# A change to a kernel

A Trainium2 kernel in raw Bass. Each change is traced through the code before it is run; then its result is given, and at the end why.

## The inputs

The reference program's inputs, by name, type and shape:

~~~text
L0_attn_x: float32 [4, 1024, 256]
L0_attn_W_xproj: float32 [130, 256]
L0_attn_dt_bias: float32 [2]
L0_attn_A_log: float32 [2]
L0_attn_D: float32 [2]
L0_ffn_w1: float32 [256, 1024]
L0_ffn_b1: float32 [1024]
L0_ffn_w2: float32 [1024, 256]
L0_ffn_b2: float32 [256]
L1_attn_Wqkv: float32 [256, 768]
L1_attn_bqkv: float32 [768]
L1_attn_Wout: float32 [256, 256]
L1_attn_bout: float32 [256]
L1_attn_omega: float32 [2, 16, 16, 32]
L1_attn_quad_nodes: float32 [2]
L1_attn_quad_weights: float32 [2]
L1_ffn_router_w: float32 [8, 256]
L1_ffn_expert_bias: float32 [8]
L1_ffn_w1: float32 [8, 512, 256]
L1_ffn_w3: float32 [8, 512, 256]
L1_ffn_w2: float32 [8, 256, 512]
L1_ffn_sw1: float32 [2, 512, 256]
L1_ffn_sw3: float32 [2, 512, 256]
L1_ffn_sw2: float32 [2, 256, 512]
~~~

## The kernel

This version passes the check below. Parts that the changes do not touch are left out, as marked.

~~~python
from contextlib import ExitStack
import numpy as np
import concourse.bass as bass
from concourse import mybir
F32 = mybir.dt.float32
I32 = mybir.dt.int32
ALU = mybir.AluOpType
ACT = mybir.ActivationFunctionType
AX = mybir.AxisListType
P = 128
BATCH, SEQ, D = 4, 1024, 256
KD = D // P
# ... lines 13 to 23 left out
EXPERTS, SHARED, TOPK, HID = 8, 2, 2, 512
HM = HID // P
F32R = mybir.dt.float32r
WCOLS = 2 * KD * HID + HM * D
# ... lines 28 to 31 left out
GROUPS = (TILES * P * TOPK - EXPERTS) // SLOT + EXPERTS
# ... lines 33 to 35 left out
XW = D + 4
# ... lines 37 to 57 left out
def rsqrt(chain, v, r, t, ti, ready=None):
# ... lines 59 to 61 left out
    for n in range(3):
# ... lines 63 to 65 left out
        if n == 2 and ready is not None:
# ... lines 67 to 102 left out
QKT_AT = XTS_AT + 2 * KD * TOK * 4
# ... lines 104 to 119 left out
class Ahead:
    def __init__(self, nc, ctx, base):
# ... lines 122 to 130 left out
        self.stage = [at("stage0", [P, 2, 2, TOK], XR_AT, F32R), at("stage1", [P, 2, 2, TOK], RAW_AT, F32R)]
# ... lines 132 to 138 left out
        self.xr = at("xr", [P, 2, BATCH, XW], XR_AT)
# ... lines 140 to 149 left out
class Routed:
    def __init__(self, nc, ctx, ahead):
# ... lines 152 to 155 left out
        self.xr = nc.alloc_sbuf_tensor_at("e_xr", [P, 2, SLOT // P, XW], F32, offset=ahead.base + ROUTED_XR_AT)
# ... lines 157 to 161 left out
def stack_pair(sp, ahead, t):
    g = t % QUAD
    for n, part in enumerate((0, 0, 1)):
        sp.dma_start(ahead.fs[t // QUAD][n * MF:(n + 1) * MF, g].bitcast(F32), ahead.stage[t // QUAD][g * MF:(g + 1) * MF, part].bitcast(F32)).then_inc(ahead.stacked[t], 16)
# ... lines 166 to 175 left out
def phase_mixer(nc, x, xt, w, per_head, masks, w1, b1, w2, b2, later, ident, x2, xg, zeros_done, arow, drow,
# ... lines 177 to 182 left out
    with ExitStack() as ctx:
# ... lines 184 to 220 left out
        xr = at("xr", [P, 2, BATCH, D], QKT_AT)
# ... lines 222 to 228 left out
        after = at("after", [P, NB * P], SQ_AT)
# ... lines 230 to 240 left out
        G, T = (1, 3), (2, 0)
# ... lines 242 to 292 left out
        def _(sp):
# ... lines 294 to 315 left out
            sp.dma_start(xr[:, 0], x[0]).then_inc(xr_in[0], 16)
# ... lines 317 to 328 left out
            sp.dma_start(xr[:, 1], x[1]).then_inc(xr_in[1], 16)
# ... lines 330 to 333 left out
            def body(i, k):
                more = has_ssd(i) and (not isinstance(i, int) or i + 2 < STEPS)
                if more:
# ... lines 337 to 342 left out
                    sp.dma_start(xr[:, k], x[i + 2]).then_inc(xr_in[k], 16)
# ... lines 344 to 403 left out
        def _(pe):
# ... lines 405 to 417 left out
            def rows_of(i, k):
# ... lines 419 to 424 left out
                for b in range(BATCH):
                    for hd in range(HEADS0):
                        cols = slice(hd * HEADDIM0, (hd + 1) * HEADDIM0)
                        pe.matmul(ps[:, Y + b // HALF, (b % HALF) * D + hd * HEADDIM0:(b % HALF) * D + (hd + 1) * HEADDIM0],
                                  mt[:, b * HEADS0 + hd, :], xr[:, k, b, cols], start=b % HALF == 0 and hd == 0, stop=False, skip_group_check=True)
# ... lines 430 to 435 left out
            def state_of(i, k):
                for hd in range(HEADS0):
                    for b in (0, 2, 1, 3):
                        hf = halves[b // HALF]
                        mm = pe.matmul(ps[hf, ST, (b % HALF) * D + hd * HEADDIM0:(b % HALF) * D + (hd + 1) * HEADDIM0],
                                       bs[:, 2 * (b % HALF) + b // HALF, hd, :], xr[:, k, b, hd * HEADDIM0:(hd + 1) * HEADDIM0], start=True, stop=True, skip_group_check=True)
# ... lines 442 to 568 left out
        def _(act):
            act.dma_start(heads[:], per_head.partition_broadcast(P)).then_inc(s["heads_in"], 16)
            for dst, src in ((ids[:], ident), (tri[:], masks[0]), (strict[:], masks[1]), (ones[:], masks[2])):
                act.dma_start(dst, src).then_inc(s["masks_in"], 16)
            act.dma_start(after[:], later).then_inc(s["later_in"], 16)
            for dst, src in ((b1s[:], b1), (b2s[:], b2.partition_broadcast(P))):
                act.dma_start(dst, src).then_inc(s["bias_in"], 16)
# ... lines 576 to 675 left out
        def _(ve):
# ... lines 677 to 758 left out
            def mixed(i, k):
                ve.wait_ge(s["y_done"], i + 1)
                wait(ve, "x1_ready", i)
                for half in range(2):
                    for hd in range(HEADS0):
                        bb, cols = slice(half * HALF, (half + 1) * HALF), slice(hd * HEADDIM0, (hd + 1) * HEADDIM0)
                        last = ve.scalar_tensor_tensor(zz[:, bb, cols], xr[:, k, bb, cols], dsk[:, hd:hd + 1],
# ... lines 766 to 915 left out
def phase_attention(nc, x2, x0_in, bout, masks, x3, routed_w, wlo, ps, ids, rows_out, x2_stored, x3_stored, early, x0, fc, ahead, shared_w):
    with ExitStack() as ctx:
# ... lines 918 to 923 left out
        xr = x0
        z = ahead.zz[:, BATCH:2 * BATCH]
        xts, fs, stage, stacked, nrm, nrmi, bq, qk, sq = ahead.xts, ahead.fs, ahead.stage, ahead.stacked, ahead.nrm, ahead.nrmi, ahead.bq, ahead.qk, ahead.sq
# ... lines 927 to 1034 left out
        def _(sp):
# ... lines 1036 to 1050 left out
            def body(i):
# ... lines 1052 to 1061 left out
                if is_step(i + 2) and (not isinstance(i, int) or i + 2 < STEPS):
                    sp.wait_ge(s["x_done"], x_index(i, "FT", 1) + 1)
                    sp.dma_start(xr[:], x2[i + 2]).then_inc(s["x_in"], 16)
# ... lines 1065 to 1069 left out
                if isinstance(i, int) and i == LAST:
# ... lines 1071 to 1073 left out
                    for n in range(2):
                        sp.dma_start(ahead.xr[:, n, :, 0:D], x3[n]).then_inc(ahead.x_in[n], 16)
# ... lines 1076 to 1173 left out
        def _(pe):
# ... lines 1175 to 1179 left out
            def x_step(i, name, a, n):
                step = step_of(i, name, a)
                xp = x_bank(i, name, a)
                before = {("FQ", 0): ("FT", 1), ("BC", 1): ("BO", 3), ("BW", 0): ("BC", 1)}.get((name, a))
                fresh = n - 1
                if before is not None:
# ... lines 1186 to 1189 left out
                if name == "FT":
# ... lines 1191 to 1195 left out
                    for b in range(BATCH):
                        mm = pe.transpose(ps[:, xp, b * P:(b + 1) * P], xr[:, b, a * P:(a + 1) * P], ids[:])
# ... lines 1198 to 1276 left out
            def turn_shared_rows():
                pe.wait_ge(ahead.x_in[0], 16)
                pe.wait_ge(s["clip_done"], PAIRS_ALL)
                for kd in range(KD):
                    for b in range(BATCH):
                        mm = pe.transpose(ps[:, FB + kd, b * P:(b + 1) * P], ahead.xr[:, 0, b, kd * P:(kd + 1) * P], ids[:])
                mm.then_inc(ahead.turned, 1)
            def body(i):
                for t in range(PAIRS):
                    x_steps(i, t, Z_)
                    if pair(i, t, 0) is not None:
                        features(i, t)
                    x_steps(i, t, A_)
                    if pair(i, t, 1) is not None:
# ... lines 1291 to 1293 left out
                    if pair(i, t, 2) is not None:
# ... lines 1295 to 1312 left out
        def high_of(name, a):
            return stage[a % KD][:, 0, a // KD, :] if name in ("FM", "FN") else {"FT": xts, "BC": ctxt}[name][:, 0, a, :]
        def low_of(name, a):
            return stage[a % KD][:, 1, a // KD, :] if name in ("FM", "FN") else {"FT": xts, "BC": ctxt}[name][:, 1, a, :]
        @block.scalar
        def _(act):
# ... lines 1319 to 1374 left out
            def body(i):
                for t in range(PAIRS):
                    x_high(i, t, Z_)
                    x_high(i, t, A_)
                    if pair(i, t, 0) is not None:
                        exponentials(*pair(i, t, 0))
                    if pair(i, t, 1) is not None:
                        key_rows(*pair(i, t, 1))
                    x_high(i, t, B_)
                    if pair(i, t, 2) is not None:
# ... lines 1385 to 1405 left out
        def _(ve):
            pre = Chain(ve, s["pre_own"], 0)
            def x_evac(i, t, point):
                for _, _, name, a, n, h in x_at(i, t, point):
                    step = step_of(i, name, a)
                    src = ps[:, x_bank(i, name, a), :]
                    if name in HI:
                        ve.wait_ge(s["x_hi"], h + 1)
                        ins = ve.tensor_tensor(low_of(name, a), src, high_of(name, a).bitcast(F32), ALU.subtract)
                    else:
                        ve.wait_ge(s["x_done"], n + 1)
                        if name == "FQ":
# ... lines 1418 to 1421 left out
                            ins = ve.tensor_tensor(qk[:, a, :], src, bq[:, 0:2 * D], ALU.add)
                        elif name in ("FU", "FV"):
                            if a == 0:
                                wait(ve, "va_ready", step)
                            ins = ve.tensor_tensor(vnext[:, 2 * a:2 * a + 2, :], src.rearrange("p (b n) -> p b n", b=2),
                                                   bq[:, 2 * D:].unsqueeze(1).to_broadcast([P, 2, D]), ALU.add)
                        elif name == "BO":
                            ch = Chain(ve, s["bo_own"], 2)
                            ch.turn(4 * step + a)
                            got = src.rearrange("p (n w) -> p n w", w=VP)
# ... lines 1432 to 1438 left out
                        else:
# ... lines 1440 to 1442 left out
                            ins = ve.tensor_tensor(z[:, 2 * a:2 * a + 2].rearrange("p b d -> p (b d)"), src,
# ... lines 1444 to 1525 left out
            def body(i):
# ... lines 1527 to 1529 left out
                if front:
                    norm.turn(i)
                for t in range(PAIRS):
                    x_evac(i, t, Z_)
                    if pair(i, t, 0) is not None:
                        clip(*pair(i, t, 0))
                    x_evac(i, t, A_)
                    if isinstance(i, int) and i == 0 and t == 1:
                        ve.wait_ge(s["weights_in"], WEIGHTS)
                        ve.wait_ge(s["cleared"], 1)
                    if pair(i, t, 1) is not None:
                        mask(*pair(i, t, 1))
                    if is_step(i - 2) and not last_rows(i) and t == 0:
                        rows.turn(i - 2)
                        rows.n = BATCH
                        row_moments(rows)
                    if is_step(i - 2) and not last_rows(i) and t == 1:
                        row_guess(rows)
                    if front and t == 3:
                        squares(norm, i + 1, 1)
                    if front and t == 4:
                        norm_newton(norm, False)
                    x_evac(i, t, B_)
                    if front and t == 2:
                        squares(norm, i + 1, 0)
                    if pair(i, t, 2) is not None:
                        new_state(*pair(i, t, 2))
                    x_evac(i, t, C_)
                    if front and t == 3:
                        norm_guess(norm)
                    if front and t == 4:
                        norm_newton(norm, False)
                        norm_newton(norm, True)
                        norm.end()
                    if isinstance(i, int) and i == 0:
                        previous_rows(t)
                    if back and t == 7 and not last_rows(i):
                        rows.turn(i - 1)
                        row_stats(rows, i)
                    if isinstance(i, int) and i == LAST and 6 <= t < 8:
                        shared_low(t - 6)
                    if last_rows(i) and t == 2:
                        row_chain(rows, i)
                    if last_rows(i) and t == 3:
                        high_shared_rows()
                        low_shared_rows()
            ve.memset(state[:], 0.0).then_inc(s["cleared"], 1)
            body(0)
            body(1)
            with ve.Fori(2, LAST) as i:
                body(i)
            body(LAST)
            body(STEPS)
def phase_shared(nc, x3, x3_stored, xs_stored, ps, ids, rows_out, sw, rw, rb, masks, xs, routed_w, wall, wall_in, pos, pay, tile_expert, tile_expert_f, zeros_done, xg, ahead, shared_hl, routed):
    E = EXPERTS
    with ExitStack() as ctx:
        def sb(name, shape, dt=F32):
            return ctx.enter_context(nc.sbuf_tensor("d_" + name, shape, dt))
        def sem(name):
            return ctx.enter_context(nc.semaphore("d_" + name))
        whl, tri, xr, xhl = ahead.whl, ahead.tri, ahead.xr, ahead.xhl
        fence = sb("fence", [P, (AFTER_XHL - WHL_AT) // 4])
        ones = nc.alloc_sbuf_tensor_at("d_ones", [P, P], F32, offset=ahead.base + ONES_AT)
        xts = sb("xts", [P, KD, TOK])
        act_h = sb("act_h", [P, 2, TOK])
        g = sb("g", [P, 2, TOK])
        ghl = sb("ghl", [P, 4, 2, TOK], F32R)
        z = rows_out
        names = ("consts_in", "iota_set", "xt_ready", "logits_done", "lg_ready",
                 "silu_done", "g_ready", "ghi_ready", "glo_ready", "g_used", "z_ready", "paid", "stage_in", "staged",
                 "last_ready", "last_out", "kept_out", "diff_ready", "ex_ready", "sel_ready", "sums_done", "sums_read", "routed", "own")
        s = {n: sem(n) for n in names}
        s["stored"] = xs_stored
        s["raw_hi"], s["raw_lo"], s["turned"], s["xhi_ready"], s["xlo_ready"], s["h_done"] = (
            ahead.raw_hi, ahead.raw_lo, ahead.turned, ahead.xhi_ready, ahead.xlo_ready, ahead.h_done)
        x_in, raw_in = ahead.x_in, ahead.raw_in
        rows_in = [sem(f"rows_in{n}") for n in range(2, STEPS)]
        scattered = [sem(f"scattered{k}") for k in range(2)]
        block = ctx.enter_context(nc.Block())
        NM = SHARED * HM
        PAIR = STEPS // 2
        LAST = STEPS - 1
        ROWS = 16 * BATCH * TOPK
        T, H, O = 0, 2, 6
        BIG = 3.0e38
        assert W3AT == CC and W2AT == 2 * CC
        whlf = whl[:].rearrange("p t e n -> p t (e n)")
        spare = lambda e, lo, n: wall[:, e, lo:lo + n]
        both = wall[:].rearrange("p e n -> p (e n)")
        rows = both[:, 4 * WCOLS:6 * WCOLS].rearrange("p (i b d) -> p i b d", b=BATCH, d=D)
        raw = ahead.raw[:]
        kept = both[:, 4 * WCOLS:6 * WCOLS].rearrange("p (i k n) -> p i k n", k=KD, n=TOK)
        stage = both[:, 6 * WCOLS:6 * WCOLS + 2 * BATCH * XW].rearrange("p (k b d) -> p k b d", k=2, b=BATCH)
        used = [0]
        def small(*shape):
            n = 1
            for d in shape:
                n *= d
            lo = used[0]
            used[0] += n
            assert used[0] <= WCOLS
            flat_ = wall[:, 3, lo:lo + n]
            if len(shape) == 1:
                return flat_
            if len(shape) == 2:
                return flat_.rearrange("p (a b) -> p a b", b=shape[1])
            return flat_.rearrange("p (a b c) -> p a b c", b=shape[1], c=shape[2])
        lg, cand, oh0, oh1, incl, tmp = (small(TILES, E) for _ in range(6))
        ohs = (oh0, oh1)
        m_ = small(2, TILES)
        idx, ex = small(TILES), small(TILES)
        tot, cum = small(E, TILES), small(E, TILES)
        cnt, cnti = small(6, E), small(E).bitcast(I32)
        te, tf = small(GROUPS + 1, E), small(GROUPS + 1)
        posf, prob = small(TOPK, TILES), small(TOPK, TILES)
        iota, ioti = small(E), small(E).bitcast(I32)
        gidx, gidxi = small(GROUPS + 1), small(GROUPS + 1).bitcast(I32)
        rowi = small(STEPS, BATCH).bitcast(I32)
        rws, rbs = small(KD, E), small(E)
        last_z = ahead.zz[:, BATCH:2 * BATCH]
        last_stats, last_small, last_smalli = small(BATCH, 6), small(6, BATCH), small(BATCH).bitcast(I32)
        def rows_of(n):
            return xr[:, n, :, 0:D] if n < 2 else rows[:, n - 2]
        def turned(n):
            return xts[:] if n < 2 else kept[:, n - 2]
        def first_weights(eng):
            eng.wait_ge(s["routed"], 1)
            eng.wait_ge(wall_in, 16 * EXPERTS)
            eng.wait_ge(s["kept_out"], 16 * SHARED)
            eng.wait_ge(s["g_used"], NM * (LAST - 1) + HM)
        @block.sync
        def _(sp):
            def load_rows(n):
                sp.dma_start(rows[:, n - 2], x3[n]).then_inc(rows_in[n - 2], 16)
            def load_expert(e):
                sp.dma_start(wall[:, e], routed_w[:, e]).then_inc(wall_in, 16)
            for dst, src in ((rws, rw), (rbs, rb.partition_broadcast(P)), (ones[:], masks[2])):
                sp.dma_start(dst, src).then_inc(s["consts_in"], 16)
            swf = sw.rearrange("p e n -> p (e n)")
            for n in range(2, STEPS - 2):
                if n + 1 < NCH:
                    sp.dma_start(raw[:, (n + 1) * CC:(n + 2) * CC], swf[:, (n + 1) * CC:(n + 2) * CC]).then_inc(raw_in[n + 1], 16)
                load_rows(n)
            sp.wait_ge(x3_stored, PRIMED + 16 * (STEPS - 1))
            load_rows(STEPS - 2)
            for e in range(3):
                load_expert(e)
            sp.wait_ge(s["last_out"], 1)
            sp.dma_start(x3[STEPS - 1], z[:]).then_inc(x3_stored, 16)
            sp.wait_ge(x3_stored, PRIMED + 16 * STEPS)
            load_rows(STEPS - 1)
            sp.wait_ge(s["raw_lo"], NCH)
            for n in range(2):
                sp.dma_start(stage[:, n, :, 0:D], x3[n]).then_inc(s["stage_in"], 16)
            load_expert(7)
            xgv = xg.rearrange("(n b p) d -> n p b d", p=P, b=SLOT // P)
            for i in range(LAST):
                k = i % 2
                if i == LAST - 1:
                    sp.wait_ge(x_in[LAST % 2], 16 * (LAST // 2 + 1))
                    sp.dma_start(xs[LAST], xr[:, LAST % 2, :, 0:D]).then_inc(s["stored"], 16)
                    sp.wait_ge(s["staged"], 2 * ROWS)
                    for kk in range(2):
                        sp.wait_ge(scattered[kk], ROWS * (PAIR - 1))
                    for kk in range(2):
                        sp.dma_start(routed.xr[:, kk], xgv[kk]).then_inc(routed.x_in[kk], 16)
                    sp.dma_start(routed.paid[:], xgv[:, :, :, D:XW].rearrange("n p b d -> p n b d")).then_inc(routed.paid_in, 16)
                sp.wait_ge(s["z_ready"], i + 1)
                sp.dma_start(xs[i], z[:]).then_inc(s["stored"], 16)
                if i + 2 < STEPS:
                    sp.dma_start(xr[:, k, :, 0:D], x3[i + 2]).then_inc(x_in[k], 16)
                if i == 1:
                    sp.wait_ge(s["xhi_ready"], i + 3)
                    sp.wait_ge(s["routed"], 1)
                    load_expert(3)
                if i == 2:
                    for e in range(SHARED):
                        sp.dma_start(shared_hl[:, e], whl[:, :, e].bitcast(F32)).then_inc(s["kept_out"], 16)
                if i == 3:
                    sp.wait_ge(s["xlo_ready"], i + 3)
                    load_expert(4)
                if i == 4:
                    sp.wait_ge(s["staged"], 2 * ROWS)
                    load_expert(6)
                if i == 5:
                    sp.wait_ge(s["xlo_ready"], LAST)
                    load_expert(5)
            sp.wait_ge(s["kept_out"], 16 * SHARED)
        @block.gpsimd
        def _(gp):
            gp.iota(ioti, [[1, E]], channel_multiplier=0).then_inc(s["iota_set"], 1)
            gp.iota(gidxi, [[SLOT, GROUPS + 1]], channel_multiplier=0).then_inc(s["iota_set"], 1)
            gp.iota(rowi, [[P, STEPS], [SEQ, BATCH]], channel_multiplier=1).then_inc(s["iota_set"], 1)
# ... lines 1723 to 1743 stand in the diff
            first_weights(gp)
            first_ = expert_of(gp, tile_expert, 0)
            gp.tensor_copy(routed.whl[:, 0, 0, PART[2]], wall[:, first_, PART[2]]).then_inc(routed.whi_gp, 1)
            gp.wait_ge(routed.whi_gp, 1)
            gp.tensor_tensor(routed.whl[:, 0, 1, PART[2]], wall[:, first_, PART[2]], routed.whl[:, 0, 0, PART[2]].bitcast(F32),
                             ALU.subtract).then_inc(routed.down_lo_in[0], 16)
        @block.tensor
        def _(pe):
            def transposes(src):
                for kd in range(KD):
                    for b in range(BATCH):
                        mm = pe.transpose(ps[:, T + kd, b * P:(b + 1) * P], src[:, b, kd * P:(kd + 1) * P], ids[:])
                mm.then_inc(s["turned"], 1)
            def turn_for_logits(n):
                if n < 2:
                    pe.wait_ge(x_in[n], 16)
                else:
                    pe.wait_ge(rows_in[n - 2], 16)
                if n > 0:
                    pe.wait_ge(s["lg_ready"], n)
                transposes(rows_of(n))
            def logits(n):
                pe.wait_ge(s["xt_ready"], n + 1)
                if n == 0:
                    pe.wait_ge(s["consts_in"], 16 * 3)
                xt = turned(n)
                for b in range(BATCH):
                    for kd in range(KD):
                        mm = pe.matmul(ps[:, T + 1, b * E:(b + 1) * E], xt[:, kd, b * P:(b + 1) * P], rws[:, kd, :],
                                       start=kd == 0, stop=kd == KD - 1)
                mm.then_inc(s["logits_done"], 1)
            def sums():
                pe.wait_ge(s["sel_ready"], 1)
                sel = tmp.rearrange("p t e -> p (t e)")
                pe.matmul(ps[:, T, 0:TILES * E], tri[:], sel, start=True, stop=True)
                pe.matmul(ps[:, T + 1, 0:TILES * E], ones[:], sel, start=True, stop=True).then_inc(s["sums_done"], 1)
            def down(i, m, first=False):
                n = NM * i + m
                pe.wait_ge(s["ghi_ready"], n + 1)
                pe.wait_ge(s["glo_ready"], n + 1)
                if m == 0:
                    wait(pe, s["z_ready"], i)
                if first and m % HM == 0:
                    pe.wait_ge(s["raw_lo"], 3 * (m // HM) + 3)
                for b in range(BATCH):
                    for q, (gp_, wp_) in enumerate(PARTS):
                        lo = W2AT + (m % HM) * D
                        mm = pe.matmul(ps[:, O + b // 2, (b % 2) * D:(b % 2 + 1) * D], ghl[:, m % 4, gp_, b * P:(b + 1) * P],
                                       whl[:, wp_, m // HM, lo:lo + D],
                                       start=m == 0 and q == 0 and b % 2 == 0, stop=m == NM - 1 and q == 2, skip_group_check=True)
                mm.then_inc(s["g_used"], 1)
            def up(k, e, m):
                for w, at in enumerate((W1AT, W3AT)):
                    for q in range(3 * KD):
                        kd, (xp, wp) = q // 3, PARTS[q % 3]
                        lo = at + kd * HID + (m % HM) * P
                        mm = pe.matmul(ps[:, H + 2 * (m % 2) + w, :], whl[:, wp, e, lo:lo + P], xhl[:, k, xp, kd, :],
                                       start=q == 0, stop=q == 3 * KD - 1)
                    mm.then_inc(s["h_done"], 1)
            def body(j, k):
                i = 2 * j + k
                zeroth, first = is_turn(j, k, 0), is_turn(j, k, 1)
                pe.wait_ge(s["xhi_ready"], i + 1)
                pe.wait_ge(s["xlo_ready"], i + 1)
                for m in range(NM):
                    n = NM * i + m
                    e, tile = m // HM, m % HM
                    if zeroth and tile == 0:
                        pe.wait_ge(s["raw_lo"], 3 * e + 2)
                    wait(pe, s["g_ready"], n - 1)
                    if not (zeroth and m == 0):
                        up(k, e, m)
                    if zeroth and m > 0:
                        logits(m - 1)
                    if first and m == 0:
                        logits(STEPS - 1)
                    if first and m == 5:
                        sums()
                    if m >= 2:
                        down(i, m - 2, zeroth)
                    elif not zeroth:
                        down(i - 1, NM + m - 2)
                    if zeroth and m > 0:
                        turn_for_logits(m)
            def turn_first_group():
                pe.wait_ge(routed.x_in[0], 16)
                for kd in range(KD):
                    for b in range(SLOT // P):
                        mm = pe.transpose(ps[:, T, kd * SLOT + b * P:kd * SLOT + (b + 1) * P], routed.xr[:, 0, b, kd * P:(kd + 1) * P], ids[:])
                mm.then_inc(routed.turned, 1)
            def first_group_tile(m):
# ... lines 1835 to 1838 left out
                pe.wait_ge(s["g_ready"], NM * LAST - 1)
# ... lines 1840 to 1848 left out
            for m in range(NM - 2, NM):
# ... lines 1850 to 1853 left out
        def _(act):
# ... lines 1855 to 1864 left out
            def body(j, k):
                i = 2 * j + k
                zeroth, first = is_turn(j, k, 0), is_turn(j, k, 1)
                for m in range(NM):
                    n = NM * i + m
# ... lines 1870 to 1875 left out
                    wait(act, s["g_used"], n - 3)
# ... lines 1877 to 1895 left out
            def high_first_group():
                act.wait_ge(routed.turned, 1)
                act.wait_ge(s["h_done"], 2 * NM * (LAST - 1))
# ... lines 1899 to 1903 left out
        def _(ve):
# ... lines 1905 to 1912 left out
            def split_kept(i, k, src):
                wait(ve, s["h_done"], 2 * NM * (i - 1))
                ve.tensor_copy(xhl[:, k, 0], src).then_inc(s["xhi_ready"], 1)
                ve.wait_ge(s["xhi_ready"], i + 1)
                ve.tensor_tensor(xhl[:, k, 1], src, xhl[:, k, 0].bitcast(F32), ALU.subtract).then_inc(s["xlo_ready"], 1)
# ... lines 1918 to 1967 left out
            def places():
# ... lines 1969 to 1971 left out
                for k in range(TOPK):
# ... lines 1973 to 1976 left out
            def output(i, k, before):
                ve.wait_ge(s["g_used"], NM * (i + 1))
                if not isinstance(i, int) or i >= 2:
                    ve.wait_ge(scattered[k], ROWS * before)
                ve.wait_ge(x3_stored, PRIMED + 16 * STEPS)
                wait(ve, s["stored"], 16 * i)
                for half in range(2):
                    bb = slice(2 * half, 2 * half + 2)
                    last_ = ve.tensor_tensor(z[:, bb], ps[:, O + half, :].rearrange("p (b d) -> p b d", b=2), xr[:, k, bb, 0:D], ALU.add)
                last_.then_inc(s["z_ready"], 1)
            def body(j, k):
                i = 2 * j + k
                zeroth, first = is_turn(j, k, 0), is_turn(j, k, 1)
                for m in range(NM):
                    n = NM * i + m
# ... lines 1992 to 2072 left out
            def low_first_group():
                src = ps[:, T, :].rearrange("p (k n) -> p k n", k=KD)
                ve.wait_ge(routed.xhi_ready, 1)
                ve.tensor_tensor(routed.xhl[:, 0, 1], src, routed.xhl[:, 0, 0].bitcast(F32), ALU.subtract).then_inc(routed.xlo_ready, 1)
# ... lines 2077 to 2079 left out
def phase_experts(nc, wall, wall_in, wlo, tile_expert, tile_expert_f, ps, ids, xg, xs, xs_stored, ahead, shared_hl, last_x3, last_xs, last_out, xs_rows, out_rows, rows_out, routed):
    SB = SLOT // P
    with ExitStack() as ctx:
# ... lines 2083 to 2086 left out
        whl, xhl, xr = routed.whl, routed.xhl, routed.xr
# ... lines 2088 to 2121 left out
        names = ("silu_done", "g_ready", "ghi_ready", "glo_ready", "g_used", "y_ready", "slot_ready", "slot_own")
# ... lines 2123 to 2126 left out
        scattered = sem("scattered")
# ... lines 2128 to 2130 left out
        T, H, O = 0, 2, 6
        part = PART
        NM = SHARED * HM
# ... lines 2134 to 2139 left out
        def _(sp):
# ... lines 2141 to 2144 left out
            def body(j, k):
                i = 2 * j + k
                if not is_turn(j, k, GROUPS - 1):
# ... lines 2148 to 2150 left out
                    wait(sp, s["g_used"], HM * i)
                    down_low(e, 1 - k)
                if not isinstance(i, int) or i + 2 < GROUPS:
                    sp.wait_ge(s["turned"], i + 1)
                    sp.dma_start(xr[:, k], xgv[i + 2]).then_inc(x_in[k], 16)
# ... lines 2156 to 2158 left out
            def shared_weights(n):
# ... lines 2160 to 2162 left out
                sp.wait_ge(s["g_used"], HM * (GROUPS - 1 + n))
# ... lines 2164 to 2171 left out
            sp.wait_ge(scattered, 16 * SB * GROUPS)
# ... lines 2173 to 2185 left out
        def _(gp):
            def high(e, k):
                gp.tensor_copy(whl[:, k, 0, part[2]], wall[:, e, part[2]]).then_inc(s["whi_gp"], 1)
            def add_rows(i, k):
                gp.wait_ge(s["y_ready"], i + 1)
                wait(gp, scattered, 16 * SB * i)
                for b in range(SB):
                    gp.indirect_dma_start(xs, bass.IndirectOffsetOnAxis(ap=slot_id[:, i, b:b + 1], axis=0), y[:, k, b, :], None,
                                          compute_op=ALU.add).then_inc(scattered, 16)
            def body(j, k):
                i = 2 * j + k
                if not is_turn(j, k, GROUPS - 1):
                    e = expert_of(gp, tile_expert, i + 1)
                    wait(gp, s["g_used"], HM * i)
# ... lines 2200 to 2206 left out
            gp.wait_ge(scattered, 16 * SB * GROUPS)
# ... lines 2208 to 2214 left out
        def _(act):
            def high(e, k):
                act.activation(whl[:, k, 0, part[1]], wall[:, e, part[1]], ACT.Copy).then_inc(s["whi_act"], 1)
            def output(i, k):
                act.wait_ge(s["g_used"], HM * (i + 1))
# ... lines 2220 to 2224 left out
            def body(j, k):
                i = 2 * j + k
                last = is_turn(j, k, GROUPS - 1)
                for m in range(HM):
# ... lines 2229 to 2232 left out
                    if m == 2 and not is_turn(j, k, 0):
                        wait(act, scattered, 16 * SB * (i - 1))
# ... lines 2235 to 2239 left out
                    wait(act, s["g_used"], n - 3)
# ... lines 2241 to 2248 left out
            for m in range(NM):
# ... lines 2250 to 2258 left out
                if m == 0:
                    act.wait_ge(scattered, 16 * SB * (GROUPS - 2))
# ... lines 2261 to 2266 left out
        def _(pe):
            def turn(k, i, rows_in):
                pe.wait_ge(x_in[k], 16 * rows_in)
                wait(pe, s["xlo_ready"], i - 1)
                for kd in range(KD):
                    for b in range(SB):
                        mm = pe.transpose(ps[:, T + k, kd * SLOT + b * P:kd * SLOT + (b + 1) * P], xr[:, k, b, kd * P:(kd + 1) * P], ids[:])
# ... lines 2274 to 2295 left out
            def down7(m):
# ... lines 2297 to 2303 left out
                for b in range(BATCH):
                    for q, (gp_, wp_) in enumerate(PARTS):
                        lo = W2AT + (m % HM) * D
                        mm = pe.matmul(ps[:, O + b // 2, (b % 2) * D:(b % 2 + 1) * D], ghl7[:, m % 4, gp_, b * P:(b + 1) * P],
                                       whl[:, SLOT_OF[e], wp_, lo:lo + D],
                                       start=m == 0 and q == 0 and b % 2 == 0, stop=m == NM - 1 and q == 2, skip_group_check=True)
                mm.then_inc(f["g7_used"], 1)
            def down(i, k, m, turn_of=None):
# ... lines 2312 to 2323 left out
                mm.then_inc(s["g_used"], 1)
# ... lines 2325 to 2354 left out
            for m in range(NM):
# ... lines 2356 to 2361 left out
            for m in range(NM - 2, NM):
                down7(m)
        @block.vector
        def _(ve):
# ... lines 2366 to 2424 left out
            def row_stats(t, src):
                ln.mark(ve.bn_stats(stats[:, t, :], src))
# ... lines 2427 to 2442 left out
            for m in range(NM):
# ... lines 2444 to 2454 left out
                for i in STATS_AT.get(m, ()):
# ... lines 2456 to 2458 left out
                if m == NM - 1:
                    scales(slice(HALF * BATCH, TILES))
            ve.wait_ge(f["g7_used"], NM)
# ... lines 2462 to 2474 left out
def build_program(nc, A, out):
# ... lines 2476 to 2487 left out
    with ExitStack() as ctx:
# ... lines 2489 to 2492 left out
        pos = sb("pos", [P, TOPK, TILES], I32)
# ... lines 2494 to 2565 left out
~~~

## The check

Each version is built for the chip and then run in the instruction-level simulator with its race detector on. The run must end, and the outputs must be finite and agree with the reference within bounds. A version can fail by a data race, a semaphore race, a deadlock, NaN or inf, wrong values, a read of memory that it has not written, or a refusal by the build. The simulator fills memory that was never written with NaN and refuses most reads of bytes that still belong to an earlier tile. The race detector takes semaphore waits and drains, with what follows from them, as order. Queue order serves between TensorE's matmuls and transposes, except in the row-tile case below; on another engine it does not order a compute instruction's write after an earlier compute instruction's read, whatever the distance. It also counts as data races, when nothing orders them, two engines on one PSUM bank and 32-partition quadrant, reads included; two matmuls from different row tiles of one tiling mode into one bank and quadrant; and two Pool instructions in which different Q7 cores both read or both write the same 16 partitions, the cores being counted from each operand's start partition. A wait on an engine's compute instruction covers its earlier compute instructions. Most reads of SBUF or PSUM bytes last written under another tensor's name are refused, padding included.

## Change 1, to the kernel above

~~~diff
--- before.py
+++ after.py
@@ -1723,21 +1723,24 @@
             gp.wait_ge(zeros_done, 16 * ZERO_DMAS)
             gp.wait_ge(s["routed"], 1)
             n_paid = 0
-            def scatter(i, src, done):
+            spread = {2: 2 * NM + 2, 3: 2 * NM + 6, 0: 2 * NM + 10, 4: 4 * NM + 1, 1: 4 * NM + 5}
+            def scatter(i, src, done, first_tile=None):
                 gp.tensor_copy(src[:, :, D:XW], pay[:, i * BATCH:(i + 1) * BATCH, :]).then_inc(s["paid"], 1)
                 gp.wait_ge(s["paid"], n_paid)
                 for b in range(BATCH):
                     for k in range(TOPK):
                         t = i * BATCH + b
+                        if first_tile is not None and k == 0:
+                            gp.wait_ge(s["g_used"], first_tile + b)
                         gp.indirect_dma_start(xg, bass.IndirectOffsetOnAxis(ap=pos[:, k, t:t + 1], axis=0), src[:, b, :], None).then_inc(done, 16)
             for i in (2, 3, 0, 4, 1, 5, 6, 7):
                 n_paid += 1
                 if i < 2:
                     gp.wait_ge(s["stage_in"], 32)
-                    scatter(i, stage[:, i], s["staged"])
+                    scatter(i, stage[:, i], s["staged"], spread.get(i))
                 else:
                     gp.wait_ge(x_in[i % 2], 16 * (i // 2 + 1))
-                    scatter(i, xr[:, i % 2], scattered[i % 2])
+                    scatter(i, xr[:, i % 2], scattered[i % 2], spread.get(i))
             gp.wait_ge(s["staged"], 2 * ROWS)
             for k in range(2):
                 gp.wait_ge(scattered[k], ROWS * (PAIR - 1))
~~~

### Trace

1. The diff, in order.
 - Hunk line 1: a dictionary `spread` maps row group 2, 3, 0, 4, 1 to a `g_used` value.
 - Hunk line 2: `scatter` gains `first_tile=None`; for `k == 0` it adds `gp.wait_ge(s["g_used"], first_tile + b)` before the indirect DMA.
 - Last lines: both call sites pass `spread.get(i)`. Buffers `stage`, `xr`, `pay`, `pos`, `xg`, and the counts of `paid`, `staged`, `scattered` stay as they were.

2. Numbers. `NM = SHARED * HM` = 2·4 = 8; SEQ/128 gives STEPS 8, LAST 7, PAIR 4; ROWS = 16·4·2 = 128. The thresholds with b = 0..3 are: group 2, 18..21; group 3, 22..25; group 0, 26..29; group 4, 33..36; group 1, 37..40. Groups 5, 6, 7 get None. `NM` exists before the gpsimd block, so the names resolve.

3. Who raises `g_used`? `mm.then_inc(s["g_used"], 1)` in `down`, on TensorE alone, so after `down(i, m)` it holds 8i+m+1. It reaches 56 by the end, and `output` already waits for such values. One engine increments it, with matmuls completing in program order per the Trainium skill's TensorE page, so each value is met by one definite increment. An added waiter creates no second source and no clear.

4. Can a new wait close a cycle with `output`? That routine waits `g_used >= NM*(i+1)` and, from i = 2, `scattered[k] >= ROWS * before`. Group 2 needs at most 21, while output(2) already needs 24. Value 21 is `down(2, 4)`, whose `m == 0` partner waited only `z_ready >= 2`, i.e. output(1), which waits for no scatter. Thus group 2 finishes.

5. Group 3 goes up to 25, which is `down(3, 0)` and waits `z_ready >= 3`, output(2). Output(2) needs group 2's 128 counts, issued earlier on the Pool queue with no need of group 3. Output(3) needs 32, above 25. The rows arrive by `x_in[1]` 32, loaded by sync at i = 1 before its `xhi_ready` wait, so no loop forms there.

6. Group 0 needs `stage_in` 32, which sync issues before its step loop, and `g_used` 29, `down(3, 4)`, past the same `z_ready` 3. Does the PE need group 0? Only sync's `staged` waits read that count, so the PE can go on.

7. Group 4 needs `x_in[0]` 48, loaded at sync i = 2, and `g_used` up to 36. `down(4, 0)` waits `z_ready >= 4`, output(3), which needs group 3 only. Output(4) needs 40 and scattered[0] at 256, which is groups 2 and 4. 36 < 40 holds.

8. Group 1 is the tightest: it waits up to 40, `down(4, 7)`, issued in body 5 at m = 1. Sync at i = 4 blocks on `s["staged"], 2 * ROWS` until this group is done. Does body 5 need something sync issues after that? x3[5] entered xr at sync i = 3, x3[6] is loaded at i = 4 before the staged wait, and `stored` 64, which output(4) needs, comes from sync i = 0..3. At i = 3 sync also waits `xlo_ready >= 6`; that lies with step 5's split, whose `h_done` demand is 2·8·4 = 64, finished by step 3's `up`. The split's exact place among the Vector instructions is left out, but output(3) is reachable by then, from steps 5 and 7.

9. Groups 5, 6, 7 wait in queue behind group 1. Output(5) needs 48 and scattered[1] at 256; group 5 starts once 40 is met, with no need of 48. Group 6's x_in[0] 64 precedes the staged wait, and group 7's x_in[1] 64 comes at sync i = 5. Then `scattered` reaches 384, matching `ROWS * (PAIR - 1)`.

10. Later reads raise one question: may a buffer be overwritten earlier than the delayed DMA? `stage` lies in expert 6's columns (2·4·260 = 2080 of 3072), and `load_expert(6)` follows `staged` 256. Each xr reload follows `z_ready`, which follows `scattered`. `pos` is allocated in `build_program`, outside expert 3's reloaded columns. `pay` is an argument, not a `small` view. xg is read only after all counts.

11. `first_weights(gp)` waits 8·6+4 = 52, beyond every new threshold, so the tail keeps its order.

12. Weighing: only waits are added, each on a single-source monotonic count, and no order is removed. The riskiest is group 1's wait for 40 against sync's `staged` stop at i = 4; it closes because `if i + 2 < STEPS` issues the next load before that stop and `down(4, 7)` needs only `z_ready` 4. The forecast is that the version passes.

Verdict before the run: it passes the check (chance of passing: 94 in 100).

### Result

The version passed the check.

## Why change 1 passed

A near version failed with a semaphore race:

~~~text
SemaphoreRace: Pool (I-7561) waits for semaphore $213 d_scattered0 >= 16, which can be met by Pool (I-7555) (incremented it to 16) and also by Pool (I-7558) (incremented it to 32): on hardware the wait may pass after either.
~~~

From that version to this one:

~~~diff
--- before.py
+++ after.py
@@ -1611,5 +1611,4 @@
         LAST = STEPS - 1
         ROWS = 16 * BATCH * TOPK
-        IN_FLIGHT = 2
         T, H, O = 0, 2, 6
         BIG = 3.0e38
@@ -1725,5 +1724,6 @@
             gp.wait_ge(s["routed"], 1)
             n_paid = 0
-            def scatter(i, src, done, n_done):
+            spread = {2: 2 * NM + 2, 3: 2 * NM + 6, 0: 2 * NM + 10, 4: 4 * NM + 1, 1: 4 * NM + 5}
+            def scatter(i, src, done, first_tile=None):
                 gp.tensor_copy(src[:, :, D:XW], pay[:, i * BATCH:(i + 1) * BATCH, :]).then_inc(s["paid"], 1)
                 gp.wait_ge(s["paid"], n_paid)
@@ -1731,6 +1731,6 @@
                     for k in range(TOPK):
                         t = i * BATCH + b
-                        if TOPK * b + k >= IN_FLIGHT:
-                            gp.wait_ge(done, ROWS * n_done + 16 * (TOPK * b + k - IN_FLIGHT + 1))
+                        if first_tile is not None and k == 0:
+                            gp.wait_ge(s["g_used"], first_tile + b)
                         gp.indirect_dma_start(xg, bass.IndirectOffsetOnAxis(ap=pos[:, k, t:t + 1], axis=0), src[:, b, :], None).then_inc(done, 16)
             for i in (2, 3, 0, 4, 1, 5, 6, 7):
@@ -1738,8 +1738,8 @@
                 if i < 2:
                     gp.wait_ge(s["stage_in"], 32)
-                    scatter(i, stage[:, i], s["staged"], i)
+                    scatter(i, stage[:, i], s["staged"], spread.get(i))
                 else:
                     gp.wait_ge(x_in[i % 2], 16 * (i // 2 + 1))
-                    scatter(i, xr[:, i % 2], scattered[i % 2], i // 2 - 1)
+                    scatter(i, xr[:, i % 2], scattered[i % 2], spread.get(i))
             gp.wait_ge(s["staged"], 2 * ROWS)
             for k in range(2):
~~~

The change paces the scatter, and pacing could most easily have broken in the choice of count to wait on. The near version waited on the scatters' own semaphore: `gp.wait_ge(done, ROWS * n_done + 16 * (TOPK * b + k - IN_FLIGHT + 1))`. With `IN_FLIGHT = 2`, group 2's third DMA waits for `d_scattered0 >= 16` while two DMAs are in flight. The message says that I-7555 and I-7558 can each meet it. The Trainium skill's DMA page gives the rule: two DMAs in flight on one semaphore make an intermediate value ambiguous.

The passing line waits `gp.wait_ge(s["g_used"], first_tile + b)` instead. In the printed lines only TensorE's `mm.then_inc(s["g_used"], 1)` raises that count, and the TensorE page says matmuls complete in program order, so each value has one source. `done` is still shared, but it is waited at group totals: `output(2)` needs 128, and group 4 cannot add to it earlier, because its rows load after `z_ready` 3, which is `output(2)`.

No deadlock follows. Group 1's highest threshold is 40. Sync's `staged` stop at i = 4 comes after `sp.wait_ge(s["z_ready"], i + 1)`, whose `output(4)` already needed `g_used` 40.

On a chip. No chip run of this version is shown, and a pass in the simulator leaves that open.

The trace in hindsight. The forecast was right. Step 3 decided it: a single in-order source for `g_used`. Steps 4 to 9 take up the deadlock question with correct thresholds.

Step 6, "Only sync's `staged` waits read that count", is false: Pool's tail also has `gp.wait_ge(s["staged"], 2 * ROWS)`. TensorE up to `down(3, 4)`, which group 0 awaits, still does not need it.

Step 12, "`down(4, 7)` needs only `z_ready` 4", is false: `down` also waits `ghi_ready` and `glo_ready` at 40, and body 5, which issues it, waits `xhi_ready` and `xlo_ready` at 6. Step 4's "waited only `z_ready >= 2`" drops the same kind of wait: `down(2, 0)` also waits `ghi_ready` and `glo_ready` at 17.

Step 10, "Each xr reload follows `z_ready`, which follows `scattered`", is false for the reloads at i = 0 and 1: `output(0)` and `output(1)` wait for no scatter. No harm follows, because groups 0 and 1 are scattered from `stage`.

Step 8 leaves the split's place among the Vector instructions to left-out lines. The pass settles, for the simulator, that no deadlock arises there.

To carry over. When waits are added to pace DMAs, check that each increment that a wait does not count is ordered after the wait or after the increments that it counts: a partial count of a semaphore shared by unordered DMAs in flight fails this, while a count raised by in-order matmuls meets it. Then check that the thresholds close no cycle with the consumers of those DMAs.
